# Two output buffers for the normalised blocks, and an earlier place for the violation-count matmul on TensorE

A Trainium2 kernel in raw Bass, reviewed for correctness before it was run.

## The reference

~~~python
import numpy as np
import jax
import jax.numpy as jnp
def _softmax(x, axis=-1):
    return jax.nn.softmax(x, axis=axis)
def _gelu(x):
    return jax.nn.gelu(x, approximate=True)
def _silu(x):
    return jax.nn.silu(x)
def _sigmoid(x):
    return jax.nn.sigmoid(x)
def _layernorm(x, axis=-1, eps=1e-05):
    m = jnp.mean(x, axis=axis, keepdims=True)
    v = jnp.var(x, axis=axis, keepdims=True)
    return (x - m) / jnp.sqrt(v + eps)
def _scatter_add(tgt, idx, src, axis=0):
    return tgt.at[idx].add(src)
def _segment_sum(src, seg, n):
    return jax.ops.segment_sum(src, seg, n)
kernel_name = 'mk_gnn_resnorm_d1_gnn_r8_4d5555'
def setup_inputs(seed: int=0):
    np.random.seed(seed)
    _w = jnp.asarray
    def _rec_inputs():
        import jax
        import jax.numpy as jnp
        _gk = jax.random.key(seed)
        x = -0.000202 + 1 * jax.random.normal(jax.random.fold_in(_gk, 1), (12500, 128), jnp.float32)
        src = jax.random.randint(jax.random.fold_in(_gk, 2), (200000,), 0, 12500, jnp.int32)
        dst = jnp.minimum((12500 * jax.random.uniform(jax.random.fold_in(_gk, 3), (200000,)) ** 2.0).astype(jnp.int32), 99999)
        _o = jnp.argsort(dst, stable=True)
        src = src[_o]
        dst = dst[_o]
        edge_type_9 = jax.random.randint(jax.random.fold_in(_gk, 12), (200000,), 0, 9, jnp.int32)
        return (x, src, dst, edge_type_9)
    x, src, dst, edge_type_9 = _rec_inputs()
    def _L0_gnn_setup():
        import jax, jax.numpy as jnp
        import numpy as np
        NUM_EDGE_TYPES = 8
        HIDDEN = 128
        N_NODES = 6250
        N_EDGES = 75000
        def _gru_cell(x, h, W_ih, W_hh, b_ih, b_hh):
            H = h.shape[-1]
            gi = x @ W_ih.T + b_ih
            gh = h @ W_hh.T + b_hh
            i_r, i_z, i_n = (gi[:, :H], gi[:, H:2 * H], gi[:, 2 * H:])
            h_r, h_z, h_n = (gh[:, :H], gh[:, H:2 * H], gh[:, 2 * H:])
            r = jax.nn.sigmoid(i_r + h_r)
            z = jax.nn.sigmoid(i_z + h_z)
            n = jnp.tanh(i_n + r * h_n)
            return (1.0 - z) * n + z * h
        key = jax.random.key(seed)
        ks = jax.random.split(key, 10)
        H = HIDDEN
        h = jax.random.normal(ks[0], (N_NODES, H), dtype=jnp.float32)
        edge_index = jax.random.randint(ks[1], (2, N_EDGES), 0, N_NODES, dtype=jnp.int32)
        edge_type = jax.random.randint(ks[2], (N_EDGES,), 0, NUM_EDGE_TYPES + 1, dtype=jnp.int32)
        s = 1.0 / np.sqrt(H)
        W_msg = jax.random.uniform(ks[3], (H, H), jnp.float32, -s, s)
        b_msg = jax.random.uniform(ks[4], (H,), jnp.float32, -s, s)
        edge_embed = jax.random.normal(ks[5], (NUM_EDGE_TYPES + 1, H), dtype=jnp.float32)
        W_ih = jax.random.uniform(ks[6], (3 * H, H), jnp.float32, -s, s)
        W_hh = jax.random.uniform(ks[7], (3 * H, H), jnp.float32, -s, s)
        b_ih = jax.random.uniform(ks[8], (3 * H,), jnp.float32, -s, s)
        b_hh = jax.random.uniform(ks[9], (3 * H,), jnp.float32, -s, s)
        return {'h': h, 'edge_index': edge_index, 'edge_type': edge_type, 'num_nodes': N_NODES, 'W_msg': W_msg, 'b_msg': b_msg, 'edge_embed': edge_embed, 'W_ih': W_ih, 'W_hh': W_hh, 'b_ih': b_ih, 'b_hh': b_hh}
    _L0_gnn_all = _L0_gnn_setup()
    _L0_gnn_in = {k: v for k, v in _L0_gnn_all.items() if k in ('W_msg', 'b_msg', 'edge_embed', 'W_ih', 'W_hh', 'b_ih', 'b_hh')}
    del _L0_gnn_all
    return {'x': x, 'src': src, 'dst': dst, 'edge_type_9': edge_type_9, 'L0_gnn_W_msg': _L0_gnn_in['W_msg'], 'L0_gnn_b_msg': _L0_gnn_in['b_msg'], 'L0_gnn_edge_embed': _L0_gnn_in['edge_embed'], 'L0_gnn_W_ih': _L0_gnn_in['W_ih'], 'L0_gnn_W_hh': _L0_gnn_in['W_hh'], 'L0_gnn_b_ih': _L0_gnn_in['b_ih'], 'L0_gnn_b_hh': _L0_gnn_in['b_hh']}
def reference(x, src, dst, edge_type_9, L0_gnn_W_msg, L0_gnn_b_msg, L0_gnn_edge_embed, L0_gnn_W_ih, L0_gnn_W_hh, L0_gnn_b_ih, L0_gnn_b_hh):
    import jax
    import jax.numpy as jnp
    def _L0_gnn_ref(h, edge_index, edge_type, num_nodes, W_msg, b_msg, edge_embed, W_ih, W_hh, b_ih, b_hh):
        import jax, jax.numpy as jnp
        import numpy as np
        NUM_EDGE_TYPES = 8
        HIDDEN = 128
        N_NODES = 6250
        N_EDGES = 75000
        def _gru_cell(x, h, W_ih, W_hh, b_ih, b_hh):
            H = h.shape[-1]
            gi = x @ W_ih.T + b_ih
            gh = h @ W_hh.T + b_hh
            i_r, i_z, i_n = (gi[:, :H], gi[:, H:2 * H], gi[:, 2 * H:])
            h_r, h_z, h_n = (gh[:, :H], gh[:, H:2 * H], gh[:, 2 * H:])
            r = jax.nn.sigmoid(i_r + h_r)
            z = jax.nn.sigmoid(i_z + h_z)
            n = jnp.tanh(i_n + r * h_n)
            return (1.0 - z) * n + z * h
        src = edge_index[0]
        dst = edge_index[1]
        src_h = h[src] @ W_msg.T + b_msg
        emb = edge_embed[jnp.clip(edge_type, 0, NUM_EDGE_TYPES)]
        msg = src_h + emb
        messages = jax.ops.segment_sum(msg, dst, num_segments=num_nodes)
        h_new = _gru_cell(messages, h[:num_nodes], W_ih, W_hh, b_ih, b_hh)
        result = jnp.zeros_like(h).at[:num_nodes].set(h_new)
        return result
    edge_index = jnp.stack([src, dst])
    x = _layernorm(x + _L0_gnn_ref(x, edge_index, edge_type_9, 12500, L0_gnn_W_msg, L0_gnn_b_msg, L0_gnn_edge_embed, L0_gnn_W_ih, L0_gnn_W_hh, L0_gnn_b_ih, L0_gnn_b_hh), axis=-1)
    return x
_drawn_inputs = setup_inputs
def setup_inputs(seed=0):
    import zlib
    import numpy as np
    out = dict(_drawn_inputs(seed))
    spreads = {}
    factors = {'L0_gnn_b_ih': 5.821, 'L0_gnn_b_hh': 7.52}
    for name, (base, spread) in spreads.items():
        noise = np.random.default_rng([zlib.crc32(name.encode()), seed]).standard_normal(out[name].shape)
        drawn = base * np.exp(spread * noise) if base else spread * noise
        out[name] = jnp.asarray(drawn.astype(out[name].dtype))
    for name, factor in factors.items():
        out[name] = (out[name] * factor).astype(out[name].dtype)
    return out
~~~

## The kernel before

This version passed the check below.

Parts that the change does not touch are left out, as marked.

~~~python
import math
import concourse.bass as bass
from concourse import mybir
from contextlib import ExitStack
N, H, E, NT = 12500, 128, 200000, 9
P = 128
G = 4
TILES = 1564
ND = 3328
BN = 256
FB = 128
RUN = 16
NQ = ND // FB
CB0 = ND // BN
MOST = 4
HI = 98
HC = NT + HI
TAIL = N - (HI - 1) * P
SPREAD = math.sqrt(E * math.sqrt(ND / N) * (1 - math.sqrt(ND / N)))
T0 = int((E * math.sqrt(ND / N) - 4.5 * SPREAD) // (G * P)) * G
TC = int((E * math.sqrt(ND / N) + 4.5 * SPREAD) // P) + 2
NG = TILES - T0
GROUPS = NG // G
EP = TILES * P
W = 96
NB = 3
RING = 17
OB = 4
KB = 3 * OB
ROUNDS = TILES // RING
GP = 256
R = 4 * BN
NBLK = (N + BN - 1) // BN
ACC = N + 100
DUMP = N
ND2 = 2 * NT
TW = (G - 1) * ND2 + P
BIAS = (32, 64)
EPS = 1e-5
MARGIN = 100.0
PARTS = 49
XU = 4
UNITS = -(-HI // XU)
PRE = UNITS + 2
LEAD = 4
REST = 8
AHEAD = 3
SWITCH = 22
FIRST = 4
STEPS = (3, 4)
READY = 6
SHIFT = 5
TURN_AT = (15, 18)
XS = 3 * HI * H // 2
BW = HC * FB // 2
F32 = mybir.dt.float32
BF16 = mybir.dt.bfloat16
F16 = mybir.dt.float16
F32R = mybir.dt.float32r
I32 = mybir.dt.int32
U16 = mybir.dt.uint16
ALU = mybir.AluOpType
ACT = mybir.ActivationFunctionType
AX = mybir.AxisListType.X
ET = mybir.EngineType
def place(rank):
    return N * (rank / E) ** 2
def width(g):
    r = min(E, T0 * P + 512 * (g + 1))
    nodes = 512 * 2.0 * N * r / (E * E)
    return min(W, 4 * math.ceil((nodes + 7.0 * math.sqrt(512.0) * nodes / 512 + 4) / 4))
def tiles_for(n, m):
    mean = E * (math.sqrt((n + m) / N) - math.sqrt(n / N))
    return math.ceil((mean + 5.5 * math.sqrt(mean) + 1) / P)
def windows_of(run):
    out, n = [], run * RUN
    while n < (run + 1) * RUN:
        m = max([1] + [k for k in range(2, MOST + 1) if n % RUN + k <= RUN and tiles_for(n, k) == 1])
        out.append((n, m, tiles_for(n, m)))
        n += m
    return out
def even_blocks():
    work = {r: sum(t for _, _, t in windows_of(r)) for r in range(ND // RUN)}
    blocks = [[] for _ in range(NQ)]
    for r in sorted(work, key=lambda r: -work[r]):
        room = [b for b in blocks if len(b) < FB // RUN]
        min(room, key=lambda b: sum(work[k] for k in b)).append(r)
    blocks.sort(key=lambda b: sum(work[k] for k in b))
    return [r for b in blocks[:1] + blocks[:0:-1] for r in b]
RUNS = even_blocks()
NODES = [r * RUN + k for r in RUNS for k in range(RUN)]
PLACE = {n: i for i, n in enumerate(NODES)}
DS = [(n, m, k, tiles) for r in RUNS for n, m, tiles in windows_of(r) for k in range(tiles)]
SLOTS_N = len(DS)
J = -(-SLOTS_N // P)
PIECES = [(0, 4), (4, 8), (8, J)]
TURNS = [(a, min(a + 4, J)) for a in range(0, J, 4)]
BANKS = ND // MOST
def pieces(e):
    n, m, _, _ = DS[e]
    out, d = [], 0
    while d < m:
        b, held = divmod(PLACE[n] + d, MOST)
        w = min(m - d, MOST - held)
        out.append((b, held, d, w))
        d += w
    return out
BANK_LAST = {b: e for e in range(SLOTS_N) for b, _, _, _ in pieces(e)}
# ... lines 109 to 114 left out
STAGES = ("cn", "hh", "su", "rz", "t2", "th", "yt", "bn", "sd", "ln")
SLOTS = (("cn",), ("hh",), ("su", "rz"), ("t2", "th", "zero"), ("yt",), (), ("bn",), ("sd",), ("ln",))
# ... lines 117 to 130 left out
def schedule():
# ... lines 132 to 136 left out
    def pick(g, top):
        if first and added >= 2 * (first[0] + 1):
            return first.pop(0)
        if main and (g >= GROUPS or top - MARGIN >= BN * (main[0] + 1)):
            return main.pop(0)
        return None
    def step(g, top):
        nonlocal done, low, clear
        out = []
        for a in list(active):
            slot = a.pop(0)
            for it in slot:
                if it[0] == "zero":
                    clear = max(clear, BN * (it[2] + 1) + R)
            out += slot
            if not a:
# ... lines 153 to 158 left out
        if b is not None:
            slots = [[(s, done, b) for s in slot if s != "zero" or b >= CB0] for slot in SLOTS]
            if b >= CB0:
                low = BN * (b + 1)
                if b + 1 < NBLK and (BN * (b + 1) - ND) % R == 0:
                    slots[5].append(("wrap", b + 1))
            done += 1
# ... lines 166 to 197 left out
ITEMS, LB, UB, LATE = schedule()
WG = [width(g) for g in range(GROUPS)]
ORDER = [it[2] for it in ITEMS if it[0] == "hh"]
POS = {b: i for i, b in enumerate(ORDER)}
STORES = [BN // RUN if b < CB0 else 2 if b == NBLK - 1 else 1 for b in ORDER]
def stored(i):
    return 16 * sum(STORES[:i + 1])
def updates_before():
# ... lines 206 to 216 left out
BEFORE = updates_before()
# ... lines 218 to 223 left out
def gnn_kernel(nc, x, xT, xN, srcT, dstT, typT, dstG, dstC, dstS, dstB, rec, srcA, typA, dstE, low, table, masks,
               wmsg, bmsg, embT, wihT, whhT, bih, bhh, out):
    ctx = ExitStack()
    with ctx:
        def sb(name, shape, dt=F32):
            return ctx.enter_context(nc.sbuf_tensor(name, shape, dt))
        def pb(name, shape):
            return ctx.enter_context(nc.psum_tensor(name, shape, F32))
        def sem(name):
            return ctx.enter_context(nc.semaphore(name))
# ... lines 234 to 255 left out
        sortI = early(TILES + 1).bitcast(I32)
        gm = early(2 * GP).rearrange("p (a g) -> p a g", a=2)
        idx = sb("idx", [P, NG], I32)
        rel = sb("rel", [P, GROUPS, G], F16)
        typ = sb("typ", [P, NG], F16)
        prm = sb("prm", [P, 2, J * P, 2], F16)
        lo, key = (prm[:, c, :, :] for c in range(2))
        dtyp = sb("dtyp", [P, J * P], F16)
        words = prm[:, :, :, :].rearrange("p c n t -> p (c n t)").bitcast(F32)
        fineI = words[:, 0:J * P].bitcast(I32).rearrange("p (j e) -> p j e", j=J)
        one = sb("one", [P, 1])
        gbI = sb("gbI", [1, GROUPS], I32)
        vi = sb("vi", [1, 8])
        flag = sb("flag", [1, 1], I32)
        iota = sb("iota", [P, MOST * HC], F16)
        ident = sb("ident", [P, P])
        nid = sb("nid", [P, P], BF16)
        pid = sb("pid", [P, P], BF16)
        xg = sb("xg", [P, RING, 3 * H], BF16)
        ohs = sb("ohs", [P, AHEAD, G * W])
        lbF = ohs[0:1, :, :].rearrange("p a w -> p (a w)")[:, 0:3 * GROUPS]
        tohb = sb("tohb", [P, AHEAD, TW], BF16)
        ohk = sb("ohk", [P, KB, MOST * HC], BF16)
        junk = ohk[:, :, :].rearrange("p k n -> p (k n)")
        chk = junk[0:1, 0:6 * GROUPS].bitcast(F32)
        ohl = sb("ohl", [P, KB, P], BF16)
        head = ohl[:, :, :].rearrange("p k n -> p (k n)").bitcast(F32)
        tab = head[:, 0:4 * J]
        thr, off, end, keys = (tab[:, k * J:(k + 1) * J] for k in range(4))
        cnt1, cnt2, blkI, recP = (head[:, k * J:(k + 1) * J] for k in range(4, 8))
        blkI, recP = blkI.bitcast(I32), recP.bitcast(I32)
        badc = head[:, 8 * J:9 * J + 2]
        sel = sb("sel", [P, NT - 1 + P], BF16)
        tohs = sb("tohs", [P, ND2])
        spare = sb("spare", [P, 1])
        mm = sb("mm", [P, 2, 2])
        wms = sb("wms", [P, H])
        embs = sb("embs", [P, ND2])
        bmc = sb("bmc", [P, 1])
        mask = sb("mask", [P, 2])
        wih = sb("wih", [P, 3 * H])
        wihc = sb("wihc", [P, 3 * H])
        whh = sb("whh", [P, 3 * H])
        rows = sb("rows", [P, 2, 4 * H])
        emw = sb("emw", [P, 4 * H], F32R)
        cnts = sb("cnts", [P, 2, BN], F32R)
        eps = sb("eps", [P, 1])
        xb = sb("xb", [P, BN])
        arena = sb("arena", [P, 8 * BN])
        x1 = arena[:, :].rearrange("p (c n) -> p c n", c=4)
        rz = arena[:, 0:2 * BN].rearrange("p (s n) -> p s n", s=2)
        tn = arena[:, 2 * BN:4 * BN].rearrange("p (a s h) -> p a s h", a=2, s=2)
        y = arena[:, 4 * BN:5 * BN].rearrange("p (s h) -> p s h", s=2)
        yo = arena[:, 5 * BN:6 * BN].rearrange("p (s h) -> p s h", s=2)
        den = arena[:, 6 * BN:7 * BN]
        xn = arena[:, 7 * BN:8 * BN].rearrange("p (s h) -> p s h", s=2)
        st = sb("st", [P, 2, 6])
        mv = sb("mv", [P, 2, 2])
        rs = sb("rs", [P, 2])
        sd = sb("sd", [P, 2])
        x_d = nc.dram_tensor("x_split", (N, 3 * H), BF16, kind="Internal").ap()
        g_d = nc.dram_tensor("g_scratch", (2 * GP,), F32, kind="Internal").ap()
        psb = pb("psb", [P, NB, 512])
        psf = pb("psf", [P, 2, 512])
        psg = pb("psg", [P, 512])
        pAB = pb("pAB", [P, 2, 512])
        xbank = [pAB[:, 0, :], pAB[:, 1, :], psf[:, 0, :], psf[:, 1, :]]
        g2 = psg[:, 0:2 * W].rearrange("p (a w) -> p a w", a=2)
        g2s = psg[:, 0:2 * P].rearrange("p (a w) -> p a w", a=2)
        names = ("s_idx s_gl s_dt s_tl s_lb s_w s_io s_id s_d s_mg s_sg s_bg s_fl s_tab s_dc s_so "
                 "s_blk s_ptr s_z s_bad s_sum s_prm s_tm s_te s_cp s_si s_st "
                 "s_bi s_em s_cn s_used s_oh s_grp s_acc s_ok s_kd s_eb s_fd s_toh s_tr s_sl s_main "
                 "s_e18 s_wp s_wc s_x s_xn s_hh s_pm s_rz s_t2 s_n s_y s_mv s_sd s_ln s_xc s_p1 s_xe s_p2 s_xl s_xw s_nid s_o").split()
        S = {n: sem(n) for n in names}
        s_g = [sem(f"s_g{i}") for i in range(RING)]
        s_xd = [sem(f"s_xd{i}") for i in range(4)]
        s_fine = [sem(f"s_fine{i}") for i in range(len(PIECES))]
        s_rec = [sem(f"s_rec{i}") for i in range(len(PIECES))]
        def xg32(slot):
            return xg[:, slot, 0:2 * H].bitcast(F32)
        def onehots(g):
            w = WG[g]
            f = ohs[:, g % AHEAD, 0:G * w]
            halves = f.bitcast(BF16).rearrange("p (g w k) -> p g w k", g=G, k=2)
            return f.rearrange("p (g w) -> p g w", g=G), halves[:, :, :, 1]
        def unit(u):
            return u * XU, min((u + 1) * XU, HI)
        def ring_at(b):
            o = (b * BN - ND) % R
            return slice(o, o + BN)
        def read_flag(engine):
            return nc.values_load(flag[0:1, 0:1], engines=[engine], min_val=0, max_val=100,
                                  skip_runtime_bounds_check_because="a count of violated conditions")
        def store(sp, i):
            b = ORDER[i]
            n0 = b * BN
            sp.wait_ge(S["s_ln"], i + 1)
            if b < CB0:
                for k in range(BN // RUN):
                    n, p = NODES[n0 + k * RUN], k * RUN % P
                    sp.dma_start(out[n:n + RUN, :], yo[p:p + RUN, k * RUN // P, :]).then_inc(S["s_o"], 16)
            elif b < NBLK - 1:
                sp.dma_start(out[n0:n0 + BN, :].rearrange("(s p) h -> p s h", s=2), yo[:, :, :]).then_inc(S["s_o"], 16)
            else:
                sp.dma_start(out[n0:n0 + P, :], yo[:, 0, :]).then_inc(S["s_o"], 16)
                sp.dma_start(out[n0 + P:N, :], yo[0:N - n0 - P, 1, :]).then_inc(S["s_o"], 16)
        block = ctx.enter_context(nc.Block())
        @block.sync
        def _(sp):
            sp.dma_start(coarseI, dstC.partition_broadcast(P)).then_inc(S["s_dc"], 16)
            def load_x(u):
                if u >= 4:
                    sp.wait_ge(S["s_p1"], u - 3)
                h0, h1 = unit(u)
                full = min(h1, HI - 1)
                sp.dma_start(x1[:, u % 4, 0:(full - h0) * H].rearrange("p (h f) -> p h f", f=H),
                             x[h0 * P:full * P, :].rearrange("(h p) f -> p h f", p=P)).then_inc(s_xd[u % 4], 16)
                if full < h1:
                    sp.dma_start(x1[0:TAIL, u % 4, (full - h0) * H:(h1 - h0) * H],
                                 x[full * P:N, :]).then_inc(s_xd[u % 4], 16)
            load_x(0)
            load_x(1)
            sp.dma_start(gI[:, :, :], dstG).then_inc(S["s_gl"], 16)
            load_x(2)
            load_x(3)
            sp.dma_start(typI, typT).then_inc(S["s_tl"], 16)
            sp.dma_start(sortI, dstS).then_inc(S["s_so"], 16)
            sp.dma_start(dstI, dstT).then_inc(S["s_dt"], 16)
            sp.dma_start(lbF, low).then_inc(S["s_lb"], 16)
            for u in range(4, UNITS):
                load_x(u)
            sp.wait_ge(S["s_fl"], 1)
            bad = read_flag(ET.SP)
            def split_out(u):
                h0, h1 = unit(u)
                full = min(h1, HI - 1)
                sp.wait_ge(S["s_xl"], u + 1)
                sp.dma_start(x_d[h0 * P:full * P, :].rearrange("(h p) f -> p h f", p=P),
                             xs[:, h0:full, :, :].rearrange("p h c f -> p h (c f)")).then_inc(S["s_xw"], 16)
                if full < h1:
                    sp.dma_start(x_d[full * P:N, :],
                                 xs[0:TAIL, full, :, :].rearrange("p c f -> p (c f)")).then_inc(S["s_xw"], 16)
            def finish():
                sp.wait_ge(S["s_xl"], UNITS)
                for i, b in enumerate(ORDER):
                    if i:
                        sp.wait_ge(S["s_hh"], i)
                    sp.dma_start(xb[:, :], xT[:, b * BN:(b + 1) * BN]).then_inc(S["s_x"], 16)
                    if i:
                        sp.wait_ge(S["s_y"], i)
# ... lines 406 to 409 left out
                store(sp, NBLK - 1)
                sp.wait_ge(S["s_o"], stored(NBLK - 1))
            with sp.If(bad == 0):
                for u in range(UNITS):
# ... lines 414 to 418 left out
        def _(pool):
            pool.iota(iota[:, :], [[1, MOST * HC]], base=0, channel_multiplier=0,
                      allow_small_or_imprecise_dtypes=True).then_inc(S["s_io"], 1)
            pool.memset(ident[:, :], 0.0).then_inc(S["s_id"], 1)
            pool.wait_ge(S["s_id"], 1)
# ... lines 424 to 460 left out
            with pool.If(bad == 0):
                pool.wait_ge(S["s_xw"], 16 * (UNITS + 1))
                for p in range(SWITCH * G, NG):
                    gather(p, True)
            with pool.Else():
                pool.wait_ge(S["s_si"], 16)
# ... lines 467 to 469 left out
        def _(v):
# ... lines 471 to 482 left out
            v.tensor_scalar(nid[:, :], ident[:, :], -1.0, None, ALU.mult).then_inc(S["s_nid"], 1)
            more(v.memset(one[:, :], 1.0))
            more(v.memset(eps[:, :], EPS))
            more(v.memset(psg[:, :], 0.0))
            v.wait_ge(S["s_dc"], 16)
            v.wait_ge(S["s_tab"], 16)
# ... lines 489 to 531 left out
            more(v.scalar_tensor_tensor(out=junk[:, 0:TILES], in0=sortI[:, 0:TILES], scalar=0.0,
                                        in1=sortI[:, 1:TILES + 1], op0=ALU.add, op1=ALU.is_gt,
                                        accum_out=badc[:, J:J + 1]))
            more(v.scalar_tensor_tensor(out=badc[:, J + 1:J + 2], in0=sortI[:, TILES - 1:TILES], scalar=float(ND),
                                        in1=sortI[:, 0:1], op0=ALU.max, op1=ALU.is_le))
            more(v.tensor_scalar(vi[:, 1:2], coarseI[0:1, T0:T0 + 1], float(ND), None, ALU.is_ge))
# ... lines 538 to 568 left out
            v.wait_ge(s_rec[2], 16 * (PIECES[2][1] - PIECES[2][0]))
            v.tensor_tensor(badc[:, 0:J], recI[:, :, P - 1, 1], end, ALU.is_lt).then_inc(S["s_bad"], 1)
            v.wait_ge(S["s_sum"], 1)
            link(v.tensor_reduce(vi[:, 3:4], psg[0:1, 2 * P:2 * P + J + 2], AX, ALU.add))
            link(v.tensor_reduce(vi[:, 4:5], vi[:, 0:4], AX, ALU.add))
            v.tensor_scalar(flag[:, :], vi[:, 4:5], 100.0, None, ALU.min).then_inc(S["s_fl"], 1)
# ... lines 575 to 583 left out
                line, rest = rows[:, 0, :], rows[:, 1, :]
                more(v.tensor_scalar(wihc[:, 0:2 * H], pAB[:, 0, 0:2 * H], 1.0, None, ALU.mult))
                more(v.tensor_scalar(wihc[:, 2 * H:3 * H], pAB[:, 0, 2 * H:3 * H], -1.0, None, ALU.mult))
                more(v.tensor_scalar(whh[:, H:2 * H], whh[:, H:2 * H], -1.0, None, ALU.mult))
                link(v.tensor_tensor(line, line, rest, ALU.add))
                more(v.tensor_scalar(line[0:ND2, 0:3 * H], pAB[0:ND2, 1, 0:3 * H], 1.0, None, ALU.mult))
                link(v.memset(line[0:ND2, 3 * H:4 * H], 0.0))
                link(v.tensor_scalar(line[:, 2 * H:3 * H], line[:, 2 * H:3 * H], -1.0, None, ALU.mult))
                link(v.tensor_scalar(emw[:, :], line, 1.0, None, ALU.mult))
                link(v.tensor_tensor(rest, line, emw[:, :].bitcast(F32), ALU.subtract))
                link(v.tensor_scalar(rest, rest, mask[:, 1:2], None, ALU.mult))
                v.scalar_tensor_tensor(out=emw[:, :], in0=emw[:, :].bitcast(F32), scalar=mask[:, 0:1], in1=rest,
                                       op0=ALU.mult, op1=ALU.add).then_inc(S["s_wc"], 1)
            def final(kind, i, b, slow, seen):
                n0 = b * BN
                if kind == "cn":
                    if not table_of(i, slow):
                        return
                    if last_count(i, slow):
                        v.wait_ge(S["s_pm"], last_count(i, slow))
                    if not slow:
                        v.wait_ge(S["s_acc"], seen)
                        v.tensor_copy(cnts[0:ND2, 1, :], ring[0:ND2, 1, ring_at(b)]).then_inc(S["s_cn"], 1)
                    elif b >= CB0:
                        v.tensor_copy(cnts[0:ND2, 1, :], whole[0:ND2, 1, n0:n0 + BN]).then_inc(S["s_cn"], 1)
                    else:
                        for k in range(0, BN, RUN):
                            m = NODES[n0 + k]
                            v.tensor_copy(cnts[0:ND2, 1, k:k + RUN], whole[0:ND2, 1, m:m + RUN])
                            v.tensor_copy(den[:, k:k + RUN], whole[:, 0, m:m + RUN])
                        v.drain().then_inc(S["s_cn"], 1)
                elif kind == "t2":
                    v.wait_ge(S["s_rz"], i + 1)
                    v.wait_ge(S["s_pm"], i + 1)
                    link(v.tensor_tensor(tn[:, 0, :, :], pAB[:, :, 3 * H:4 * H], rz[:, :, 0:H], ALU.mult))
                    v.tensor_tensor(tn[:, 1, :, :], tn[:, 0, :, :], pAB[:, :, 0:H], ALU.add).then_inc(S["s_t2"], 1)
                elif kind == "yt":
                    v.wait_ge(S["s_n"], i + 1)
                    v.wait_ge(S["s_xn"], 16 * (i + 1))
                    link(v.tensor_tensor(tn[:, 0, :, :], xn[:, :, :], tn[:, 1, :, :], ALU.subtract))
                    link(v.tensor_tensor(tn[:, 0, :, :], tn[:, 0, :, :], rz[:, :, H:2 * H], ALU.mult))
                    v.scalar_tensor_tensor(out=y[:, :, :], in0=xn[:, :, :], scalar=2.0, in1=tn[:, 0, :, :],
                                           op0=ALU.mult, op1=ALU.subtract).then_inc(S["s_y"], 1)
                elif kind == "bn":
                    v.wait_ge(S["s_y"], i + 1)
                    for s in range(2):
                        more(v.bn_stats(st[:, s, :], y[:, s, :]))
                    for s in range(2):
                        v.wait_ge(S["s_d"], cnt[0] - 1 + s)
                        ins = v.bn_aggr(mv[:, s, :], st[:, s, :])
                    ins.then_inc(S["s_mv"], 1)
                elif kind == "ln":
                    v.wait_ge(S["s_sd"], i + 1)
                    if i:
                        v.wait_ge(S["s_o"], stored(i - 1))
                    link(v.reciprocal(rs[:, :], sd[:, :]))
                    for s in range(2):
                        ins = v.tensor_scalar(yo[:, s, :], y[:, s, :], mv[:, s, 0:1], rs[:, s:s + 1],
                                              ALU.subtract, ALU.mult)
                    ins.then_inc(S["s_ln"], 1)
                    v.wait_ge(S["s_ln"], i + 1)
                elif kind == "zero":
                    v.wait_ge(S["s_pm"], i + 1)
                    v.wait_ge(S["s_acc"], seen)
                    v.memset(ring[:, :, ring_at(b)], 0.0).then_inc(S["s_acc"], 1)
            linked = cnt[0]
            with v.If(bad == 0):
                settle()
                regs = {}
                def prepare(it):
                    if it[0] == "G":
                        g = it[1]
                        b, w = g % AHEAD, WG[g]
                        if g >= AHEAD:
                            v.wait_ge(S["s_grp"], g - AHEAD + 1)
                        v.tensor_tensor(onehots(g)[0], rel[:, g, :].unsqueeze(2).to_broadcast([P, G, w]),
                                        iota[:, 0:w].unsqueeze(1).to_broadcast([P, G, w]), ALU.is_equal)
                        v.tensor_tensor(tohb[:, b, 0:G * ND2].rearrange("p (g u t) -> p g u t", u=2, t=NT),
                                        typ[:, g * G:g * G + G].unsqueeze(2).unsqueeze(3).to_broadcast([P, G, 2, NT]),
                                        iota[:, 0:NT].unsqueeze(1).unsqueeze(1).to_broadcast([P, G, 2, NT]),
                                        ALU.is_equal).then_inc(S["s_oh"], 1)
                    elif it[0] == "B":
                        a = it[1]
                        group = range(a, min(a + OB, SLOTS_N))
                        if a % (4 * P) == 0:
                            v.wait_ge(S["s_te"], 3 * (a // (4 * P) + 1))
                        if a >= KB:
                            v.wait_ge(S["s_kd"], a - KB + len(group))
                        k, m = len(group), max(DS[e][1] for e in group)
                        def pairs(oh, value, w):
                            w = -(-w // 2)
                            return v.tensor_tensor(
                                oh[:, a % KB:a % KB + k, 0:2 * w].rearrange("p k (c t) -> p k c t", t=2),
                                iota[:, 0:2 * w].rearrange("p (c t) -> p c t", t=2).unsqueeze(1)
                                .to_broadcast([P, k, w, 2]),
                                value[:, a:a + k, :].unsqueeze(2).to_broadcast([P, k, w, 2]), ALU.is_equal)
                        more(pairs(ohk, key, m * HC))
                        pairs(ohl, lo, P)
                        kinds = ohk[:, a % KB:a % KB + k, 0:m * HC].rearrange("p k (d c) -> p k d c", c=HC)
                        settle()
                        v.tensor_tensor(kinds[:, :, :, 0:NT],
                                        dtyp[:, a:a + k].unsqueeze(2).unsqueeze(3).to_broadcast([P, k, m, NT]),
                                        iota[:, 0:m * HC].rearrange("p (d c) -> p d c", c=HC)[:, :, NT:2 * NT]
                                        .unsqueeze(1).to_broadcast([P, k, m, NT]), ALU.is_equal).then_inc(S["s_ok"], 1)
                def load_bases(table, at, k, hi):
                    _, vals = nc.values_load_multi_w_load_instructions(
                        table[0:1, at:at + k], engines=[ET.DVE], min_val=0, max_val=hi,
                        skip_runtime_bounds_check_because="the least destination of a group is a node")
# ... lines 692 to 727 left out
            with v.Else():
# ... lines 729 to 745 left out
                                        ALU.is_equal).then_inc(S["s_toh"], 1)
                        v.wait_ge(S["s_tr"], t + 2)
                        v.memset(spare[:, :], 0.0)
                        with v.Fori(0, P) as e:
                            d = nc.values_load(dstE[0:1, bass.ds(t * P + e, 1)], engines=[ET.DVE],
                                               min_val=0, max_val=DUMP,
                                               skip_runtime_bounds_check_because="a destination is a node")
                            q = whole[:, :, bass.ds(d, 1)]
                            v.tensor_tensor(q, q, g2s[:, :, bass.ds(e, 1)], ALU.add)
                            v.drain()
                        v.drain().then_inc(S["s_sl"], 1)
                v.drain().then_inc(S["s_main"], 1)
                weights()
                for i, b in enumerate(ORDER):
                    for s in STAGES:
                        final(s, i, b, True, 0)
        @block.tensor
        def _(pe):
            def split(t):
                if t < UNITS:
                    h0, h1 = unit(t)
                    m = (h1 - h0) * H
                    pe.wait_ge(s_xd[t % 4], 16 * (t // 4 + 1) + (16 if h1 == HI else 0))
                    if t >= 4:
                        pe.wait_ge(S["s_xl"], t - 3)
                    pe.matmul(xbank[t % 4][:, 0:m], ident[:, :], x1[:, t % 4, 0:m], start=True, stop=True,
                              skip_group_check=True)
                    pe.wait_ge(S["s_xc"], t + 1)
                    pe.matmul(xbank[t % 4][:, 0:m], nid[:, :], xs[:, h0:h1, 0, :], start=False,
                              stop=True, skip_group_check=True).then_inc(S["s_p1"], 1)
                if 1 <= t <= UNITS:
                    h0, h1 = unit(t - 1)
                    m = (h1 - h0) * H
                    pe.wait_ge(S["s_xe"], t)
                    pe.matmul(xbank[(t - 1) % 4][:, 0:m], nid[:, :], xs[:, h0:h1, 1, :], start=False,
                              stop=True, skip_group_check=True).then_inc(S["s_p2"], 1)
            pe.wait_ge(S["s_id"], 2)
            pe.wait_ge(S["s_nid"], 1)
            def turn(a):
                j0, j1 = TURNS[a]
                pe.wait_ge(S["s_prm"], min(a, len(PIECES) - 1) + 1)
                for c in range(3):
                    i = 3 * a + c
                    if i >= NB:
                        pe.wait_ge(S["s_te"], i - NB + 1)
                    for j in range(j0, j1):
                        ins = pe.matmul(psb[:, i % NB, (j - j0) * P:(j - j0 + 1) * P], pre[:, c, j, :], pid[:, :],
                                        start=True, stop=True, skip_group_check=True)
                    ins.then_inc(S["s_tm"], 1)
            for t in range(PRE):
                split(t)
                if t in TURN_AT:
                    turn(TURN_AT.index(t))
            pe.wait_ge(S["s_bad"], 1)
            pe.matmul(psg[0:1, 2 * P:2 * P + J + 2], one[:, :], badc, start=True, stop=True,
                      skip_group_check=True).then_inc(S["s_sum"], 1)
            for a in range(len(TURN_AT), len(TURNS)):
                turn(a)
            pe.wait_ge(S["s_fl"], 1)
            bad = read_flag(ET.PE)
            def weights():
                pe.wait_ge(S["s_w"], 16 * 3)
                pe.wait_ge(S["s_e18"], 1)
                pe.wait_ge(S["s_xl"], UNITS)
                pe.matmul(pAB[:, 0, 0:3 * H], wms[:, :], wih[:, :], start=True, stop=True, skip_group_check=True)
                pe.matmul(pAB[0:ND2, 1, 0:3 * H], embs[:, :], wih[:, :], start=True, stop=True,
                          skip_group_check=True).then_inc(S["s_wp"], 1)
            def final(kind, i, b, slow, seen):
                if kind == "hh":
                    if i:
                        pe.wait_ge(S["s_t2"], i)
                    else:
                        pe.wait_ge(S["s_wc"], 1)
                    pe.wait_ge(S["s_x"], 16 * (i + 1))
                    for s in range(2):
                        ins = pe.matmul(pAB[:, s, H:4 * H], xb[:, s * P:(s + 1) * P], whh[:, :], start=True, stop=False,
                                        skip_group_check=True)
                    ins.then_inc(S["s_hh"], 1)
                elif kind == "su":
                    if slow:
                        pe.wait_ge(S["s_main"], 1)
                    elif b < CB0:
                        pe.wait_ge(S["s_cp"], 2 * b + 2)
                    else:
                        pe.wait_ge(S["s_acc"], seen)
                    if counted(i, slow):
                        pe.wait_ge(S["s_cn"], counted(i, slow))
                    sums = den if b < CB0 else whole[:, 0, b * BN:(b + 1) * BN] if slow else ring[:, 0, ring_at(b)]
                    for s in range(2):
                        pe.matmul(pAB[:, s, 0:3 * H], sums[:, s * P:(s + 1) * P], wihc[:, :], start=False, stop=False,
                                  skip_group_check=True)
                    for s in range(2):
                        ins = pe.matmul(pAB[:, s, :], cnts[:, table_of(i, slow), s * P:(s + 1) * P], emw[:, :],
                                        start=False, stop=True, skip_group_check=True)
                    ins.then_inc(S["s_pm"], 1)
            with pe.If(bad == 0):
                pe.wait_ge(S["s_id"], 2)
                for it in ITEMS:
                    if it[0] == "G":
                        g = it[1]
                        w = WG[g]
                        oh, oh16 = onehots(g)
                        pe.wait_ge(S["s_oh"], g + 1)
                        if g:
                            pe.wait_ge(S["s_acc"], BEFORE[("GA", g - 1)] + 1)
                        for j in range(G):
                            p = g * G + j
                            pe.wait_ge(s_g[p % RING], 16 * (p // RING + 1))
                            if g < SWITCH:
                                ins = pe.matmul(g2[:, 0, 0:w], xg32(p % RING), oh[:, j, :], start=(j == 0),
                                                stop=(j == G - 1), skip_group_check=True)
                            else:
                                for c in range(3):
                                    ins = pe.matmul(g2[:, 0, 0:w], xg[:, p % RING, c * H:(c + 1) * H], oh16[:, j, :],
                                                    start=(j == 0 and c == 0), stop=(j == G - 1 and c == 2),
                                                    skip_group_check=True)
                            ins.then_inc(S["s_used"], 1)
                        for j in range(G):
                            ins = pe.matmul(g2[:, 1, 0:w], tohb[:, g % AHEAD, j * ND2:j * ND2 + P], oh16[:, j, :], start=False,
                                            stop=(j == G - 1), skip_group_check=True)
                        ins.then_inc(S["s_grp"], 1)
                    elif it[0] == "B":
# ... lines 868 to 873 left out
                        for bank, held, d, m in pieces(e):
                            if bank >= NB and held == 0 and k == 0:
                                pe.wait_ge(S["s_eb"], bank - NB + 1)
                            ins = pe.matmul(psb[:, bank % NB, held * HC:(held + m) * HC], ohl[:, e % KB, :],
                                            ohk[:, e % KB, d * HC:(d + m) * HC], start=(k == 0), stop=(k == tiles - 1),
                                            skip_group_check=True)
                        ins.then_inc(S["s_kd"], 1)
                    elif it[0] == "F":
# ... lines 882 to 888 left out
                        for h in range(HI * f // PARTS, HI * (f + 1) // PARTS):
                            kk = P if h < HI - 1 else TAIL
                            for c in range(3):
                                ins = pe.matmul(psf[:, q % 2, 0:FB], xs[0:kk, h, c, :], Bb[q % 2][0:kk, NT + h, :],
                                                start=(h == 0 and c == 0), stop=(h == HI - 1 and c == 2),
                                                skip_group_check=True)
                        if f == PARTS - 1:
                            for t in range(NT):
                                ins = pe.matmul(psf[:, q % 2, FB:2 * FB], sel[:, NT - 1 - t:NT - 1 - t + P], Bb[q % 2][:, t, :], start=False,
                                                stop=(t == NT - 1), skip_group_check=True)
                            ins.then_inc(S["s_fd"], 1)
                    elif it[0] == "weights":
# ... lines 901 to 903 left out
            with pe.Else():
# ... lines 905 to 915 left out
                for i, b in enumerate(ORDER):
                    for s in STAGES:
                        final(s, i, b, True, 0)
        @block.scalar
        def _(act):
# ... lines 921 to 1011 left out
def kernel(x, src, dst, edge_type_9, L0_gnn_W_msg, L0_gnn_b_msg, L0_gnn_edge_embed, L0_gnn_W_ih,
# ... lines 1013 to 1029 left out
    records = np.stack([repeated(src, EP), repeated(dst, EP), repeated(typ, EP)], axis=1)
    placed = np.zeros((NBLK * BN, H), np.float32)
    placed[:N] = x[NODES + list(range(ND, N))]
    order = [2, 0, 1]
# ... lines 1034 to 1067 left out
    args = [nc.dram_tensor(f"in_{k}", a.shape, mybir.dt.from_np(a.dtype), kind="ExternalInput").ap()
            for k, a in arrays.items()]
    out = nc.dram_tensor("out_0", (N, H), F32, kind="ExternalOutput").ap()
# ... lines 1071 to 1074 left out
~~~

## The change

The change takes two waits off the critical path. The layer-norm result now alternates between the old arena slice and a new `spill` tensor, so block i can be normalised while block i-1 is still being stored. TensorE sums the violation counts at step `SUM_AT` of the split loop instead of after it. The flag `s_fl` is then known sooner, and the engines that branch on it, other than TensorE and ScalarE, can start while the last units of x are being split.

~~~diff
--- before.py
+++ after.py
@@ -50,8 +50,9 @@
 STEPS = (3, 4)
 READY = 6
 SHIFT = 5
 TURN_AT = (15, 18)
+SUM_AT = 21
 XS = 3 * HI * H // 2
 BW = HC * FB // 2
 F32 = mybir.dt.float32
 BF16 = mybir.dt.bfloat16
@@ -305,9 +306,10 @@
         x1 = arena[:, :].rearrange("p (c n) -> p c n", c=4)
         rz = arena[:, 0:2 * BN].rearrange("p (s n) -> p s n", s=2)
         tn = arena[:, 2 * BN:4 * BN].rearrange("p (a s h) -> p a s h", a=2, s=2)
         y = arena[:, 4 * BN:5 * BN].rearrange("p (s h) -> p s h", s=2)
-        yo = arena[:, 5 * BN:6 * BN].rearrange("p (s h) -> p s h", s=2)
+        spill = sb("spill", [P, BN])
+        yos = [t.rearrange("p (s h) -> p s h", s=2) for t in (arena[:, 5 * BN:6 * BN], spill[:, :])]
         den = arena[:, 6 * BN:7 * BN]
         xn = arena[:, 7 * BN:8 * BN].rearrange("p (s h) -> p s h", s=2)
         st = sb("st", [P, 2, 6])
         mv = sb("mv", [P, 2, 2])
@@ -348,8 +350,9 @@
                                   skip_runtime_bounds_check_because="a count of violated conditions")
         def store(sp, i):
             b = ORDER[i]
             n0 = b * BN
+            yo = yos[i % 2]
             sp.wait_ge(S["s_ln"], i + 1)
             if b < CB0:
                 for k in range(BN // RUN):
                     n, p = NODES[n0 + k * RUN], k * RUN % P
@@ -633,10 +636,11 @@
                         ins = v.bn_aggr(mv[:, s, :], st[:, s, :])
                     ins.then_inc(S["s_mv"], 1)
                 elif kind == "ln":
                     v.wait_ge(S["s_sd"], i + 1)
-                    if i:
-                        v.wait_ge(S["s_o"], stored(i - 1))
+                    yo = yos[i % 2]
+                    if i > 1:
+                        v.wait_ge(S["s_o"], stored(i - 2))
                     link(v.reciprocal(rs[:, :], sd[:, :]))
                     for s in range(2):
                         ins = v.tensor_scalar(yo[:, s, :], y[:, s, :], mv[:, s, 0:1], rs[:, s:s + 1],
                                               ALU.subtract, ALU.mult)
@@ -795,11 +799,12 @@
             for t in range(PRE):
                 split(t)
                 if t in TURN_AT:
                     turn(TURN_AT.index(t))
-            pe.wait_ge(S["s_bad"], 1)
-            pe.matmul(psg[0:1, 2 * P:2 * P + J + 2], one[:, :], badc, start=True, stop=True,
-                      skip_group_check=True).then_inc(S["s_sum"], 1)
+                if t == SUM_AT:
+                    pe.wait_ge(S["s_bad"], 1)
+                    pe.matmul(psg[0:1, 2 * P:2 * P + J + 2], one[:, :], badc, start=True, stop=True,
+                              skip_group_check=True).then_inc(S["s_sum"], 1)
             for a in range(len(TURN_AT), len(TURNS)):
                 turn(a)
             pe.wait_ge(S["s_fl"], 1)
             bad = read_flag(ET.PE)
~~~

## The check

The check is the build for the chip, then a run in the instruction-level simulator with its race detector on. The run must end, and the outputs must be finite and agree with the reference within bounds. The ways it can end:

A. it passes
B. a data race: two accesses to the same memory (SBUF, PSUM or DRAM) that nothing orders, a PSUM bank conflict among them
C. a semaphore race: a wait that different increments can meet, or an increment or clear that is not ordered with a wait and can change what the wait sees
D. deadlock or hang: instructions wait on each other for ever, whether the build finds the cycle, the simulator stops, or the run times out
E. NaN or inf turns up in an output or on the way
F. wrong values: finite, but they differ from the reference by more than the check allows
G. a read of memory that was never written or still holds another tile's data, or an access out of bounds
H. the build refuses the kernel: no space, an operand or instruction that the hardware rules do not allow, or a check of the builder such as low-precision accumulation
I. the chip stops the program with an error

## The review, before the run

**Output buffers and `s_o` (highest risk).** VectorE writes `yos[i % 2]` in `ln`, and the SP queue reads it in `store`. Forward order is sound: `sp.wait_ge(S["s_ln"], i + 1)` precedes the DMAs, and both sides choose the buffer by the same `i`.

The reverse order is `if i > 1: v.wait_ge(S["s_o"], stored(i - 2))`. In the old code `ln` i waited for `stored(i - 1)`. That was every increment issued so far, because store i cannot start before `ln` i, so only the full set could meet the wait.

Now store i-1 may be in flight at that wait. SP issues it once `s_ln` reaches i, that is, after `ln` i-1. `ln` i-1 itself waited only for `stored(i - 3)`. Nothing visible makes store i-1 wait for store i-2, and both increment the one semaphore `s_o`.

With numbers: a block with `b < CB0` is stored by BN/RUN = 16 DMAs, 256 increments. A middle later block is one DMA, 16 increments.
- Two consecutive later blocks: the wait needs base + 16. Early increments of store i-1 can fill part of these 16 while store i-2 still reads `yos[i % 2]`.
- An early block then a later one: early increments of store i-1 can likewise fill part of the 256. A 16-row store may then still be reading.
- Two early blocks: increments of any of the 32 DMAs count toward the wait.

Issue order on SP does not repair this. The Trainium skill's DMA page says that completion is not FIFO per issuing engine, and that two in-flight DMAs on one semaphore can meet each other's wait. It advises one semaphore per in-flight slot.

The rest of the visible kernel keeps to that. `s_xd[u % 4]` has four semaphores for four x1 slots, `s_g` has one per ring slot, and `s_rec` one per piece. `s_x` and `s_xn` have one load in flight at a time. `s_xw` and the last `s_o` wait use totals. This is the only visible partial count over DMAs that can overlap. Two semaphores indexed by `i % 2` would close it.

In the simulator store i-2 will probably have landed in time, so values should be right. The detector should object to the wait itself.

**Earlier sum.** UNITS = 25 and PRE = 27, so t = 21 is reached exactly once and `s_sum` is still raised once. SP's last load, u = 24, needs `s_p1` ≥ 21, which units 0 to 20 supply. SP therefore does not hold up step 21. `s_bad` now has to arrive without the splits of units 22 to 24. If VectorE evacuated those units before `s_bad`, this would be a cycle. Its code there is partly left out. The visible wait just before `s_bad` is `s_rec[2]`, and `turn` already waits for `s_prm` at t = 15 and 18.

**Earlier `s_fl`.** The flag can now rise before the last splits finish. `split_out` waits for `s_xl` per unit, and `finish` and `weights` wait for `s_xl` ≥ UNITS. TensorE still runs the split loop in order before its branch. The arena is therefore not reloaded over live x1 data.

**PSUM.** The sum writes row 0 of `psg` from column 256, while the splits use `pAB` and `psf`. The `psg` memset precedes `s_bad` on VectorE. `badc` aliases `ohl`, but `ohl` is overwritten by one-hots only after `s_fl`, hence after the sum has read it.

**Space and shapes.** `spill` is 256 fp32, 1 KiB per partition. SBUF looks tight, though a rough sum with J near 13 still fits if the left-out `ring` shares space. Both views are [128, 2, 128]. `ln` writes both halves before any store reads them. The last block stores 84 rows of half 1. The arithmetic is unchanged.

The least trusted place is `v.wait_ge(S["s_o"], stored(i - 2))`.

Chances: A 21%, B 4%, C 64%, D 6%, E 0.5%, F 1%, G 0.5%, H 2.5%, I 0.5%.

Forecast: C

## The result

The version failed with a semaphore race.

~~~text
SemaphoreRace: DVE (I-11304) waits for semaphore $163 s_o >= 16, which can be met by SP (I-174) (incremented it to 16) and also by SP (I-180) (incremented it to 32): on hardware the wait may pass after either.
~~~

## The repair

A later version passed the same check. Against the failing version:

~~~diff
--- before.py
+++ after.py
@@ -196,19 +196,19 @@
     while active or first or main:
         items += step(GROUPS, N)
     return items, lb, ub, late
 ITEMS, LB, UB, LATE = schedule()
 WG = [width(g) for g in range(GROUPS)]
 ORDER = [it[2] for it in ITEMS if it[0] == "hh"]
 POS = {b: i for i, b in enumerate(ORDER)}
 STORES = [BN // RUN if b < CB0 else 2 if b == NBLK - 1 else 1 for b in ORDER]
 def stored(i):
-    return 16 * sum(STORES[:i + 1])
+    return 16 * sum(STORES[i % 2:i + 1:2])
 def updates_before():
     n, start, out = 0, 0, {}
     for it in ITEMS:
         if it[0] in ("G", "end"):
             start = n
         if it[0] in ("cn", "su"):
             out[(it[0], it[1])] = start
         out[it] = n
         if it[0] == "wrap":
@@ -321,21 +321,22 @@
         psf = pb("psf", [P, 2, 512])
         psg = pb("psg", [P, 512])
         pAB = pb("pAB", [P, 2, 512])
         xbank = [pAB[:, 0, :], pAB[:, 1, :], psf[:, 0, :], psf[:, 1, :]]
         g2 = psg[:, 0:2 * W].rearrange("p (a w) -> p a w", a=2)
         g2s = psg[:, 0:2 * P].rearrange("p (a w) -> p a w", a=2)
         names = ("s_idx s_gl s_dt s_tl s_lb s_w s_io s_id s_d s_mg s_sg s_bg s_fl s_tab s_dc s_so "
                  "s_blk s_ptr s_z s_bad s_sum s_prm s_tm s_te s_cp s_si s_st "
                  "s_bi s_em s_cn s_used s_oh s_grp s_acc s_ok s_kd s_eb s_fd s_toh s_tr s_sl s_main "
-                 "s_e18 s_wp s_wc s_x s_xn s_hh s_pm s_rz s_t2 s_n s_y s_mv s_sd s_ln s_xc s_p1 s_xe s_p2 s_xl s_xw s_nid s_o").split()
+                 "s_e18 s_wp s_wc s_x s_xn s_hh s_pm s_rz s_t2 s_n s_y s_mv s_sd s_ln s_xc s_p1 s_xe s_p2 s_xl s_xw s_nid").split()
         S = {n: sem(n) for n in names}
         s_g = [sem(f"s_g{i}") for i in range(RING)]
+        s_o = [sem(f"s_o{i}") for i in range(2)]
         s_xd = [sem(f"s_xd{i}") for i in range(4)]
         s_fine = [sem(f"s_fine{i}") for i in range(len(PIECES))]
         s_rec = [sem(f"s_rec{i}") for i in range(len(PIECES))]
         def xg32(slot):
             return xg[:, slot, 0:2 * H].bitcast(F32)
         def onehots(g):
             w = WG[g]
             f = ohs[:, g % AHEAD, 0:G * w]
             halves = f.bitcast(BF16).rearrange("p (g w k) -> p g w k", g=G, k=2)
@@ -350,24 +351,24 @@
                                   skip_runtime_bounds_check_because="a count of violated conditions")
         def store(sp, i):
             b = ORDER[i]
             n0 = b * BN
             yo = yos[i % 2]
             sp.wait_ge(S["s_ln"], i + 1)
             if b < CB0:
                 for k in range(BN // RUN):
                     n, p = NODES[n0 + k * RUN], k * RUN % P
-                    sp.dma_start(out[n:n + RUN, :], yo[p:p + RUN, k * RUN // P, :]).then_inc(S["s_o"], 16)
+                    sp.dma_start(out[n:n + RUN, :], yo[p:p + RUN, k * RUN // P, :]).then_inc(s_o[i % 2], 16)
             elif b < NBLK - 1:
-                sp.dma_start(out[n0:n0 + BN, :].rearrange("(s p) h -> p s h", s=2), yo[:, :, :]).then_inc(S["s_o"], 16)
+                sp.dma_start(out[n0:n0 + BN, :].rearrange("(s p) h -> p s h", s=2), yo[:, :, :]).then_inc(s_o[i % 2], 16)
             else:
-                sp.dma_start(out[n0:n0 + P, :], yo[:, 0, :]).then_inc(S["s_o"], 16)
-                sp.dma_start(out[n0 + P:N, :], yo[0:N - n0 - P, 1, :]).then_inc(S["s_o"], 16)
+                sp.dma_start(out[n0:n0 + P, :], yo[:, 0, :]).then_inc(s_o[i % 2], 16)
+                sp.dma_start(out[n0 + P:N, :], yo[0:N - n0 - P, 1, :]).then_inc(s_o[i % 2], 16)
         block = ctx.enter_context(nc.Block())
         @block.sync
         def _(sp):
             sp.dma_start(coarseI, dstC.partition_broadcast(P)).then_inc(S["s_dc"], 16)
             def load_x(u):
                 if u >= 4:
                     sp.wait_ge(S["s_p1"], u - 3)
                 h0, h1 = unit(u)
                 full = min(h1, HI - 1)
@@ -405,19 +406,20 @@
                         sp.wait_ge(S["s_hh"], i)
                     sp.dma_start(xb[:, :], xT[:, b * BN:(b + 1) * BN]).then_inc(S["s_x"], 16)
                     if i:
                         sp.wait_ge(S["s_y"], i)
                     sp.dma_start(xn[:, :, :], xN[b]).then_inc(S["s_xn"], 16)
                     if i > 1:
                         store(sp, i - 2)
                 store(sp, NBLK - 2)
                 store(sp, NBLK - 1)
-                sp.wait_ge(S["s_o"], stored(NBLK - 1))
+                for i in (NBLK - 2, NBLK - 1):
+                    sp.wait_ge(s_o[i % 2], stored(i))
             with sp.If(bad == 0):
                 for u in range(UNITS):
                     split_out(u)
                 finish()
             with sp.Else():
                 finish()
         @block.gpsimd
         def _(pool):
             pool.iota(iota[:, :], [[1, MOST * HC]], base=0, channel_multiplier=0,
@@ -633,19 +635,19 @@
                         more(v.bn_stats(st[:, s, :], y[:, s, :]))
                     for s in range(2):
                         v.wait_ge(S["s_d"], cnt[0] - 1 + s)
                         ins = v.bn_aggr(mv[:, s, :], st[:, s, :])
                     ins.then_inc(S["s_mv"], 1)
                 elif kind == "ln":
                     v.wait_ge(S["s_sd"], i + 1)
                     yo = yos[i % 2]
                     if i > 1:
-                        v.wait_ge(S["s_o"], stored(i - 2))
+                        v.wait_ge(s_o[i % 2], stored(i - 2))
                     link(v.reciprocal(rs[:, :], sd[:, :]))
                     for s in range(2):
                         ins = v.tensor_scalar(yo[:, s, :], y[:, s, :], mv[:, s, 0:1], rs[:, s:s + 1],
                                               ALU.subtract, ALU.mult)
                     ins.then_inc(S["s_ln"], 1)
                     v.wait_ge(S["s_ln"], i + 1)
                 elif kind == "zero":
                     v.wait_ge(S["s_pm"], i + 1)
                     v.wait_ge(S["s_acc"], seen)
~~~

## Which parts matter

Each of these was run through the same check:

- only the part of the repair at lines 205 to 205 (from `return 16 * sum(STORES[:i + 1])`) of the failing version: failed with a semaphore race, as before
- the repair without its part at lines 205 to 205 (from `return 16 * sum(STORES[:i + 1])`) of the failing version: deadlocked ("DeadlockException: Deadlock detected! / simulate(): machine quiescent with 18 timeline(s) still parked — deadlock: /   core 0 I-11412: parked on SemWait { wait: SyncWait { sync_type: semaphore, id: 181, ant_name: Some("s_o1"), wait_mode: sem_ge_imm, wait_value: Some(32), wait_reg: None }, receive_overhead_ns: 7 }")

## Why

**The fault.** VectorE and SP take turns on two buffers, `yos[i % 2]`, but every store DMA still raises the one semaphore `s_o`. The wait that frees a buffer became a partial count:

`if i > 1: v.wait_ge(S["s_o"], stored(i - 2))`

In the version before, `ln` i waited for `stored(i - 1)`. Store i-1 is the newest store that can exist at that point, because `store` i begins with `sp.wait_ge(S["s_ln"], i + 1)`. That wait needed every increment issued so far, so nothing else could meet it.

In the failing version store i-1 can be in flight while `ln` i waits for store i-2. The repair's context shows the SP loop. Store 1 is issued in trip i = 3, after `s_hh` ≥ 3, `s_y` ≥ 3 and `s_ln` ≥ 2. None of these follows `ln` 2, and none waits for store 0 to complete.

**The message.** The tool reports a wait for `s_o >= 16`. `stored` is strictly increasing and starts at 16 × `STORES[0]`. The value 16 is therefore `stored(0)`, the wait of `ln` i = 2, and `ORDER[0]` is a block stored by one DMA.

I-174 and I-180 are six apart. From the DMA of store 0 to the first DMA of store 1, the SP loop has six statements: a wait, the `xb` load, a wait, the `xn` load, a wait and the store. So the two fit stores 0 and 1. Store 0 takes the count to 16 and store 1 takes it to 32. If some of store 1's increments land early, they help to meet the wait while store 0 may still be reading `yos[0]`.

**The repair.** It has two halves, and the runs show that both are needed.

- Two semaphores, `s_o[i % 2]`, are used in every `then_inc` of `store`, in the `ln` wait and in the final wait. On one parity, store i cannot be issued before `ln` i has passed its wait. The increments that can exist on `s_o[i % 2]` are then exactly those the wait asks for. This is again a full count, so it orders store i-2 before the overwrite and does more than silence the check.
- `stored` becomes `16 * sum(STORES[i % 2:i + 1:2])`, the total of one parity.

The second half alone failed with the same kind of race. The increments still share one semaphore, and `stored(0)` is still 16.

The first half alone deadlocked, parked on `s_o1` ≥ 32. With the old `stored`, that value is `stored(1)`, so `STORES[1]` is also 1. In block order, the waiter is `ln` 3 on VectorE, which wants 32 from `s_o[1]`. Store 1 has supplied 16. The next increment comes from store 3 on SP, which stands behind `s_ln` ≥ 4, and only `ln` 3 raises `s_ln` to 4 after its wait. SP's own waits on these semaphores come only at the end and ask for far more, so they are not the parked one.

The final loop over `NBLK - 2` and `NBLK - 1` follows from the split: the end of the kernel now waits on both semaphores.

**Not involved.** The `spill` tensor, the choice of buffer by `i % 2` and the move of the sum to `SUM_AT` are all unchanged in the version that passed.

**Not settled.** The tool reported one ambiguous wait. With the ids read as above, its message has store 0 raise `s_o` to 16 and store 1 raise it to 32, which is the harmless order. No run shows whether the outputs of the failing version would have been right.

## On a chip

It can do harm on a chip: the wait may pass on increments from store i-1, and `ln` then overwrites `yos[i % 2]` while store i-2 is still reading it, so rows of the wrong block reach `out`. This rests on the Trainium skill's DMA page, which says that completion is not FIFO per issuing engine and that two DMAs in flight on one semaphore can meet each other's wait. How often the timing would allow it was not run.

## The review in hindsight

The review was right, in cause, place and letter. The deciding step was comparing the old and the new wait by asking which increments can exist when each is reached: the old one "was every increment issued so far", while in the new code "store i-1 may be in flight at that wait". Its first worked case, two consecutive later blocks with base + 16, is the one the tool reported, with base 0. It also separated values, which it expected to be right in the simulator, from the ambiguity of the wait, and so chose C over B or F.

The proposed cure is incomplete as worded: "Two semaphores indexed by `i % 2` would close it." That leaves out `stored`, which sums the increments of both parities. The run of the repair without its change to `stored` deadlocked on `s_o1` ≥ 32. Counting what `s_o[1]` holds at `ln` 3 gives 16 × `STORES[1]` from store 1 alone against `stored(1)` = 16 × (`STORES[0]` + `STORES[1]`), and would have shown this before any run.

The concern about the earlier sum was closed by the later version, which keeps it and passes.

## What to carry to other kernels

When one buffer becomes two and a wait is relaxed from the latest transfer to the one before it, check whether that wait still needs every increment that can have been issued on its semaphore. If a later DMA on the same semaphore can be in flight and nothing makes it wait for the earlier one, the count no longer says which DMA finished, so give each buffer its own semaphore and make the same check on each. Recompute the awaited totals per semaphore at the same time: here the split without the new totals traded the race for a deadlock.
